# A change to a kernel

A Trainium2 kernel in raw Bass. Each change is traced through the code before it is run; then its result is given, and at the end why.

## The inputs

From the reference program:

~~~python
kernel_name = 'mk_gps_d1_gnn_r32_65b0d6'
~~~

The reference program's inputs, by name, type and shape:

~~~text
x: float32 [3125, 256]
src: int32 [53125]
dst: int32 [53125]
edge_weight: float32 [53125]
L0_gnn_W: float32 [256, 256]
L0_gnn_b: float32 [256]
L0_mix_Wqkv: float32 [768, 256]
L0_mix_ln1_g: float32 [256]
L0_mix_ln1_b: float32 [256]
L0_mix_W1: float32 [256, 256]
L0_mix_b1: float32 [256]
L0_mix_W2: float32 [256, 256]
L0_mix_b2: float32 [256]
L0_mix_ln2_g: float32 [256]
L0_mix_ln2_b: float32 [256]
L0_ffn_Wr: float32 [256, 8]
L0_ffn_br: float32 [8]
L0_ffn_W1: float32 [8, 256, 512]
L0_ffn_b1: float32 [8, 512]
L0_ffn_W2: float32 [8, 512, 256]
L0_ffn_b2: float32 [8, 256]
L0_ffn_gamma: float32 [256]
L0_ffn_beta: float32 [256]
~~~

## The kernel

This version passes the check below. Parts that the changes do not touch are left out, as marked.

~~~python
import concourse.bass as bass
from concourse import mybir
from contextlib import ExitStack, contextmanager
def gps_layer_program(nc, x, row, col, weight, gnn_wT, gnn_b, qkv_wT, ln1_g, ln1_b, mix_w1T, mix_b1,
                      mix_w2T, mix_b2, ln2_g, ln2_b, router_w, router_b, exp_w1, exp_b1, exp_w2, exp_b2,
                      ffn_g, ffn_b, out, xg_dram):
    f32, bf16, i32, u32 = mybir.dt.float32, mybir.dt.bfloat16, mybir.dt.int32, mybir.dt.uint32
    f32r = mybir.dt.float32r
    ALU, ACT, AX = mybir.AluOpType, mybir.ActivationFunctionType, mybir.AxisListType
    P = 128
    N, C = out.shape
    TILES = x.shape[0] // P
    PAIRS = TILES // 2
    LAST = N - (TILES - 1) * P
    H, HD = 8, C // 8
    HH = H // 2
    CC = C // P
    EPS_ATTN, EPS_LN = 1e-6, 1e-5
    NE, FF = exp_w1.shape[0], exp_w1.shape[2]
    FJ = FF // P
    TOPK = 2
    CAPACITY = float(-(-N * 5 // (4 * NE)))
    EK = row.shape[1]
    GC = 13
    NG = EK // GC
    LC = 64
    assert NG * GC == EK and NG % 4 == 0 and TILES + GC + (TILES * (P - 1)) // P <= LC
    HAND = 6
    HANDS = 3
    RC = HANDS * HAND
    ROUNDS = 2 * PAIRS
    COLS = -(-(EK + TILES - 1) // HAND) * HAND
    TAIL = COLS // HAND - ROUNDS * HANDS
    assert TAIL == 2 and COLS <= 512
    VE = P + HH
    NH = TOPK * FJ
    BLK = 2 * P
    UPS = 4
    NBLK = N // BLK
    EARLY = PAIRS // 2
    assert NBLK == PAIRS and NBLK % 2 == 0 and NH == 8
    ctx = ExitStack()
    with ctx:
        def sb(name, shape, dt=f32):
            return scope.enter_context(nc.sbuf_tensor(name, shape, dt))
        def sem(name):
            return ctx.enter_context(nc.semaphore(name))
        scope = ctx
        X = sb("X", [P, TILES * C])
        XN = sb("XN", [P, TILES * C])
        XS = sb("XS", [P, 2, C])
        ST = sb("ST", [P, TILES * 6])
        MV = sb("MV", [P, TILES, 2])
        SD = sb("SD", [P, TILES])
        RS = sb("RS", [P, TILES])
        NM = sb("NM", [P, TILES])
# ... lines 57 to 59 left out
        eps_ln = sb("eps_ln", [P, 1])
        ident = sb("ident", [P, P])
        iota = sb("iota", [P, P])
        iota_c = sb("iota_c", [P, COLS])
        ones = sb("ones", [P, P])
# ... lines 65 to 67 left out
        zeros = sb("zeros", [P, P])
        RW = sb("RW", [P, CC, NE])
        RB = sb("RB", [1, NE])
        mhalf = sb("mhalf", [P, 1])
        scope = ctx.enter_context(ExitStack())
# ... lines 73 to 91 left out
        SIX = sb("SIX", [P, COLS], i32)
        BID = sb("BID", [1, ROUNDS + 1, -(-RC // 4) * 4], i32)
        VX = sb("VX", [P, 2, CC, VE])
        scope = ctx.enter_context(ExitStack())
        EROW = sb("EROW", [P, EK], i32)
        ECOL = sb("ECOL", [P, EK], i32)
        EW = sb("EW", [P, EK])
# ... lines 99 to 111 left out
        scope = ctx.enter_context(ExitStack())
# ... lines 113 to 141 left out
        scope = sort_scope
        LH = sb("LH", [P, 4, GC, LC])
        AS = sb("AS", [P, 4, GC, P])
        OI = sb("OI", [P, 4, GC, P])
        LD = sb("LD", [P, GC, P])
        GSW = sb("GSW", [P, 2, P])
        GSP = sb("GSP", [P, 2, P])
        OJ = sb("OJ", [P, 2, COLS])
# ... lines 150 to 156 stand in the diff
        EXK = sb("EXK", [P, 2, C])
        KS = sb("KS", [P, 2, C])
# ... lines 159 to 169 left out
        ST2 = sb("ST2", [P, 2, 2, 6])
        MV2 = sb("MV2", [P, 2, 2, 2])
# ... lines 172 to 184 stand in the diff
        W1H = sb("W1H", [P, TOPK, CC, FF], f32r)
        W1L = sb("W1L", [P, TOPK, CC, FF], f32r)
        W2H = sb("W2H", [P, NH, C], f32r)
        W2L = sb("W2L", [P, NH, C], f32r)
        FB1 = sb("FB1", [P, TOPK, FJ])
        FB2 = sb("FB2", [P, TOPK, C])
        B2C = sb("B2C", [P, C])
# ... lines 192 to 195 left out
        ST3 = sb("ST3", [P, 2, 6])
        MV3 = sb("MV3", [P, 2, 2])
# ... lines 198 to 207 stand in the diff
        x_in = sem("x_in")
        w_in = sem("w_in")
# ... lines 210 to 237 left out
        as_ready = sem("as_ready")
# ... lines 239 to 242 left out
        oj_ready = [sem(f"oj_ready{j}") for j in range(2)]
        placed = [sem(f"placed{j}") for j in range(2)]
# ... lines 245 to 253 stand in the diff
        x_added = [sem(f"x_added{s}") for s in range(2)]
        a_xs = [sem(f"a_xs{s}") for s in range(2)]
# ... lines 256 to 281 left out
        var2 = sem("var2")
        sd2 = sem("sd2")
# ... lines 284 to 290 stand in the diff
        f_qh = sem("f_qh")
# ... lines 292 to 299 stand in the diff
        r_exp = sem("r_exp")
        topi_ready = sem("topi_ready")
        topw_ready = sem("topw_ready")
# ... lines 303 to 308 stand in the diff
        hl_ready = sem("hl_ready")
        down_done = [sem(f"down_done{s}") for s in range(2)]
        y_read = [sem(f"y_read{s}") for s in range(2)]
        w1_split = sem("w1_split")
        b2_ready = sem("b2_ready")
        res_ready = sem("res_ready")
        v3_ready = sem("v3_ready")
        rs3_ready = sem("rs3_ready")
# ... lines 317 to 340 stand in the diff
            def mark(self, ins):
                ins.then_inc(self.s, 1)
                self.n = self.n + 1
                self.local += 1
            def settle(self):
                self.eng.wait_ge(self.s, self.n)
            def link(self, ins):
                self.mark(ins)
                self.settle()
            @contextmanager
            def loop(self, trips, per, first=0):
                base = self.n
                with self.eng.Fori(first, first + trips) as i:
                    self.n, self.local = i * per + (base - first * per), 0
                    yield i
                    assert self.local == per, (self.local, per)
                self.n = base + trips * per
        @block.sync
        def _(sp):
# ... lines 360 to 368 left out
            sp.dma_start(L1G[:, :], ln1_g).then_inc(w_in, 16)
            sp.dma_start(L1B[:, :], ln1_b).then_inc(w_in, 16)
            for dst, src in ((B2R, mix_b2), (L2G, ln2_g), (L2B, ln2_b),
                             (FG, ffn_g), (FB, ffn_b), (GNB[:, :], gnn_b)):
                sp.dma_start(dst, src.to_broadcast([P, C])).then_inc(w_in, 16)
            sp.dma_start(B1C[:, :], mix_b1).then_inc(w_in, 16)
            sp.dma_start(RW[:, :, :], router_w.rearrange("(c p) o -> p c o", p=P)).then_inc(w_in, 16)
            sp.dma_start(RB[:, :], router_b).then_inc(w_in, 16)
            def store_xg(h, q, n=2):
                for s in range(n):
                    sp.wait_ge(xg_evac[s], 2 * h + (q + 1))
                sp.dma_start(xg_dram[bass.ds((4 * h + 2 * q) * P, n * P), :].rearrange("(t p) c -> p t c", p=P),
                             XGS[:, q, 0:n, :]).then_inc(xg_out[q], 16)
            with sp.Fori(0, PAIRS // 2) as h:
# ... lines 383 to 398 stand in the diff
            with sp.Fori(0, NBLK) as b:
                store_out(b, 0)
                store_out(b, 1)
            store_out(NBLK, 0, LAST)
            for s in range(2):
                sp.wait_ge(out_done[s], 16 * (NBLK + (s == 0)))
        @block.gpsimd
        def _(pool):
# ... lines 407 to 410 left out
            pool.tensor_copy(iota[:, :], iota_i[:, 0:P]).then_inc(iota_ready, 1)
# ... lines 412 to 450 left out
            with pool.Fori(0, TILES) as t:
                pool.tensor_tensor(X[:, tile(t)], X[:, tile(t)], L2B, ALU.add).then_inc(x_biased, 1)
            def columns_and_rows(i):
                for s in range(4):
                    pool.wait_ge(lh_ready, 4 * i + (s + 1))
                    if not first_of(i):
                        pool.wait_ge(grp_done, 4 * i + (s - 3))
                    pool.tensor_tensor(AS[:, s, :, LC:2 * LC], LH[:, s, :, :], per_chunk(EPC, i, s, LC), ALU.mult).then_inc(ap_ready, 1)
# ... lines 459 to 501 stand in the diff
                pool.wait_ge(v3_ready, n + 1)
# ... lines 503 to 518 stand in the diff
        def _(act):
            act.wait_ge(pool_const, 1)
            act.wait_ge(aggr_done, 1)
            act.activation(SD[:, :], MV[:, :, 1], ACT.Sqrt, bias=eps_ln[:, 0:1]).then_inc(std_ready, 1)
            act.wait_ge(rstd_ready, 1)
            def normalise(i, s):
                act.wait_ge(tp_done[s], i)
                act.wait_ge(xn_kept[s], i)
                act.activation(XS[:, s, :], X[:, tile(2 * i + s)], ACT.Identity, bias=NM[:, bass.ds(2 * i + s, 1)],
                               scale=RS[:, bass.ds(2 * i + s, 1)]).then_inc(xs_ready[s], 1)
            def xg_evacuate(h, q, s):
                act.wait_ge(g_done[s], 2 * h + (q + 1))
                act.wait_ge(xg_out[q], h * 16)
                act.copy(XGS[:, q, s, :], bank[1 + s][:, 0:C]).then_inc(xg_evac[s], 1)
# ... lines 533 to 615 left out
            def b_std(i, slots, m, var, sd):
                act.wait_ge(var, i + 1)
                act.activation(SD2[:, m, 0:len(slots)], MV2[:, m, 0:len(slots), 1], ACT.Sqrt, bias=eps_ln[:, 0:1]).then_inc(sd, 1)
            def b_normalise(i, slots):
                act.wait_ge(nm1, i + 1)
                act.wait_ge(x1tp, i)
                for s in slots:
                    act.activation(XS[:, s, :], TX[:, s, :], ACT.Identity, bias=NM2[:, s:s + 1],
                                   scale=RS2[:, 0, s:s + 1]).then_inc(x1_ready[s], 1)
            def b_hidden(i, slots):
# ... lines 626 to 630 left out
                for c in range(CC):
                    act.activation(XT[:, c, 0:len(slots), :], turned[:, :, c, :], ACT.Identity,
                                   bias=L1B[:, c:c + 1], scale=L1G[:, c:c + 1]).then_inc(x1t, 1)
# ... lines 634 to 656 left out
            b_std(PAIRS - 3, (0, 1), 1, var2, sd2)
            b_normalise(PAIRS - 1, (0, 1))
            b_hidden(PAIRS - 1, (0, 1))
            b_std(PAIRS - 2, (0, 1), 1, var2, sd2)
            b_std(PAIRS, (0,), 0, var1, sd1)
# ... lines 662 to 708 stand in the diff
            V = nc.vector
            def bcast(ap, shape):
                return ap.to_broadcast(shape)
# ... lines 712 to 723 stand in the diff
                chain.settle()
                return V.scalar_tensor_tensor(out=MV[:, lo:hi, 1], in0=nm, scalar=1.0 / C, in1=rs, op0=ALU.mult, op1=ALU.add)
            UN = 5
            assert TILES % UN == 0
            def tile_statistics(t, done):
                V.bn_stats(ST[:, bass.ds(t * 6, 6)], X[:, tile(t)]).then_inc(done, 1)
# ... lines 730 to 826 left out
            def slot_rank(g):
                at = lambda s: bass.ds((2 * g + s) * GC, GC)
                so_far = chain.n
                for s in range(2):
                    dve.wait_ge(rank_done[s], g + 1)
                    dve.wait_ge(dve_step, so_far - 1 + s)
                    V.tensor_tensor(PRD[:, s, :, :], bank[4 + s][:, 0:TILES * GC].rearrange("p (b k) -> p b k", k=GC),
                                    OH[:, :, at(s)], ALU.mult).then_inc(rank_read[s], 1)
                for s in range(2):
                    dve.wait_ge(rank_read[s], g + 1)
                    chain.mark(V.tensor_reduce(SLOT[:, at(s)], PRD[:, s, :, :].rearrange("p b k -> p k b"), AX.X, ALU.add))
            with chain.loop(NG // 2, 2) as g:
                slot_rank(g)
            chain.settle()
            chain.link(V.tensor_copy(SLOTI[:, :], SLOT[:, :]))
# ... lines 842 to 847 stand in the diff
            dve.wait_ge(lanes_ready, 1)
            def pair_operands(i, j):
                pair = (2 * j, 2 * j + 1)
                for s in pair:
                    if not first_of(i):
                        dve.wait_ge(ap_ready, 4 * i + (s - 3))
                    if not first_of(i):
                        dve.wait_ge(as_ready, 4 * i + (s - 3))
                    V.tensor_tensor(LH[:, s, :, :], per_row(LC), per_chunk(LCOL, i, s, LC), ALU.is_equal).then_inc(lh_ready, 1)
                for s in reversed(pair):
                    if not first_of(i):
                        dve.wait_ge(grp_done, 4 * i + (s - 3))
                    if s == pair[1]:
# ... lines 861 to 867 stand in the diff
            pair_operands(0, 1)
            with dve.Fori(1, NG // 4) as i:
# ... lines 870 to 875 left out
            V.tensor_scalar(SIX[:, :], SPI[:, :], 7, None, ALU.arith_shift_right).then_inc(slots_ready, 1)
            chain.settle()
            chain.link(V.tensor_copy(SLO[:, :], SLI[:, :]))
            def targets(r, cols=RC):
                _, base = nc.values_load_multi_w_load_instructions(
                    BID[0:1, bass.ds(r, 1), 0:cols].rearrange("p a c -> p (a c)"), engines=[mybir.EngineType.DVE],
                    min_val=0, max_val=(TILES - 1) * C,
                    skip_runtime_bounds_check_because="BID counts the buckets whose first column is at or before the "
# ... lines 884 to 887 left out
            def select(r, h, k):
                at = bass.ds(r * RC + (h * HAND + k), 1)
                V.tensor_scalar(SEL[:, k, :], iota[:, :], SLO[:, at], SW[:, at], ALU.is_equal, ALU.mult).then_inc(sel_ready[k % 2], 1)
            def add(base, r, h, k):
# ... lines 892 to 922 left out
            for c in range(CC):
                ins = V.tensor_tensor(KVM[:, c, :], bank[4][:, c * VE:(c + 1) * VE], hmask[:, :], ALU.mult)
# ... lines 925 to 970 left out
            def b_update(i, slots, r, h, k):
                n = len(slots)
                dve.wait_ge(sd2, i + 1)
                chain.link(V.reciprocal(RS2[:, 1, 0:n], SD2[:, 1, 0:n]))
                for s in range(2):
                    dve.wait_ge(x_added[s], nth(r, h, k + 1 - s))
                for s in slots:
                    dve.wait_ge(y_used[s], i + 1)
                    xt = X[:, tile(2 * i + s)]
                    chain.mark(V.scalar_tensor_tensor(out=xt, in0=TN[:, s, :], scalar=RS2[:, 1, s:s + 1], in1=xt,
                                                      op0=ALU.mult, op1=ALU.add))
                chain.settle()
# ... lines 983 to 1004 left out
            hand(base, ROUNDS, 0)
            b_update(PAIRS - 2, (0, 1), ROUNDS, 0, HAND)
            b_attend(PAIRS, (0,))
            b_out(PAIRS - 1, (0, 1))
# ... lines 1009 to 1089 stand in the diff
                    dve.wait_ge(gelu_done, b * NH + (n + 1))
                    V.tensor_tensor(HFL[:, par, n, 0:width], HF[:, s, 0:width], HFH[:, par, n, 0:width].bitcast(f32),
                                    ALU.subtract).then_inc(hl_ready, 1)
            def out_statistics(b, s):
                dve.wait_ge(down_done[s], b + 1)
                dve.wait_ge(res_ready, 4 * b + 2 * (s + 1))
                V.tensor_tensor(Y[:, s, :], bank[4 + s][:, 0:C], XN[:, tile(2 * b + s)], ALU.add).then_inc(y_read[s], 1)
                dve.wait_ge(y_read[s], b + 1)
                chain.mark(V.bn_stats(ST3[:, s, :], Y[:, s, :]))
                settle_for_aggr()
                chain.link(V.bn_aggr(MV3[:, s, :], ST3[:, s, :]))
                V.tensor_scalar(VE3[:, s:s + 1], MV3[:, s, 1:2], EPS_LN, None, ALU.add).then_inc(v3_ready, 1)
            def out_norm(b, s):
                chain.mark(V.scalar_tensor_tensor(out=YN[:, s, :], in0=Y[:, s, :], scalar=MV3[:, s, 0:1], in1=FG,
                                                  op0=ALU.subtract, op1=ALU.mult))
                dve.wait_ge(rs3_ready, 2 * b + (s + 1))
                dve.wait_ge(out_done[s], b * 16)
# ... lines 1107 to 1126 stand in the diff
        @block.tensor
        def _(pe):
            T = nc.tensor
            pe.wait_ge(gw_in, 16)
            pe.wait_ge(pool_const, 1)
            def transpose_tile(into, src):
                for c in range(CC):
                    ins = T.transpose(into[:, c * P:(c + 1) * P], src[:, c * P:(c + 1) * P], ident[:, :])
                return ins
# ... lines 1136 to 1165 left out
            def rank(g, s):
                G = 2 * g + s
                pe.wait_ge(rank_read[s], g)
                at = bass.ds(G * GC, GC)
# ... lines 1170 to 1311 left out
            hand(ROUNDS, 0)
            b_project(PAIRS - 1, (0, 1))
            hand(ROUNDS, 1, range(0, 2))
            b_transpose(PAIRS, (0,))
# ... lines 1316 to 1357 stand in the diff
                    ins = T.matmul(into, left, right, start=(m == 0), stop=(m == len(terms) - 1))
                return ins
            def up(b, n, width):
# ... lines 1361 to 1367 stand in the diff
            def down(b, par, u):
                if u == 0:
                    pe.wait_ge(hl_ready, b * NH + NH)
                pe.wait_ge(y_read[u], b)
# ... lines 1372 to 1390 stand in the diff
    import concourse.bacc as _bacc
# ... lines 1392 to 1421 left out
    for name, a in laid.items():
        a = _np.ascontiguousarray(a)
        arrays[f"in_{name}"] = a
        args.append(nc.dram_tensor(f"in_{name}", a.shape, _mybir.dt.from_np(a.dtype), kind="ExternalInput").ap())
    f32 = _mybir.dt.float32
    args.append(nc.dram_tensor("out_0", (n, c), f32, kind="ExternalOutput").ap())
    args.append(nc.dram_tensor("xg_rows", (tiles * 128, c), f32, kind="Internal").ap())
# ... lines 1429 to 1431 left out
~~~

## The check

Each version is built for the chip and then run in the instruction-level simulator with its race detector on. The run must end, and the outputs must be finite and agree with the reference within bounds. A version can fail by a data race, a semaphore race, a deadlock, NaN or inf, wrong values, a read of memory that it has not written, or a refusal by the build. The simulator fills memory that was never written with NaN and refuses most reads of bytes that still belong to an earlier tile.

## Change 1, to the kernel above

~~~diff
--- before.py
+++ after.py
@@ -150,7 +150,6 @@
         scope.close()
         scope = until_ffn
         QT = sb("QT", [P, CC, TILES * P])
-        IDXS = sb("IDXS", [P, HANDS, HAND], i32)
         RING = sb("RING", [P, RC, C])
         SEL = sb("SEL", [P, HAND, P])
         NK = sb("NK", [P, 2, C])
@@ -172,13 +171,15 @@
         SD2 = sb("SD2", [P, 2, 2])
         RS2 = sb("RS2", [P, 2, 2])
         HS = sb("HS", [P, CC, 2, P])
+        FB1A = sb("FB1A", [P, NE, FJ])
+        apart = sb("apart", [P, 400])
+        FW1A = sb("FW1A", [P, NE, CC, FF])
         scope.close()
         scope = ctx
         QH = sb("QH", [P, CC, TILES * P], f32r)
         QL = sb("QL", [P, CC, TILES * P], f32r)
-        MEANR = sb("MEANR", [1, C])
+        NMS = sb("NMS", [P, 1])
         MEAN = sb("MEAN", [P, CC])
-        NMS = sb("NMS", [P, 1])
         R = sb("R", [1, 12, NE])
         RI = sb("RI", [1, NE], u32)
         WB = sb("WB", [P, TOPK])
@@ -198,10 +199,7 @@
         VE3 = sb("VE3", [P, 2])
         RS3 = sb("RS3", [P, 2])
         scope = ctx.enter_context(ExitStack())
-        FW1 = sb("FW1", [P, TOPK, CC, FF])
         FW2 = sb("FW2", [P, NH, C])
-        scope.close()
-        scope = ctx
         HFH = sb("HFH", [P, 2, NH, BLK], f32r)
         HFL = sb("HFL", [P, 2, NH, BLK], f32r)
         bank = [ctx.enter_context(nc.psum_tensor(f"bank{n}", [P, 512], f32)) for n in range(8)]
@@ -245,9 +243,7 @@
         lanes_ready = sem("lanes_ready")
         table_done = sem("table_done")
         slots_ready = sem("slots_ready")
-        idx_first = sem("idx_first")
         x_biased = sem("x_biased")
-        idx_staged = [sem(f"idx_staged{h}") for h in range(HANDS)]
         gathered = [sem(f"gathered{h}") for h in range(HANDS)]
         sel_ready = [sem(f"sel_ready{s}") for s in range(2)]
         chunk_mm = [sem(f"chunk_mm{s}") for s in range(2)]
@@ -284,7 +280,7 @@
         b_done = sem("b_done")
         f_stats = sem("f_stats")
         f_var = sem("f_var")
-        f_rs = sem("f_rs")
+        f_sd = sem("f_sd")
         f_rstd = sem("f_rstd")
         f_xn = sem("f_xn")
         f_tp = sem("f_tp")
@@ -292,8 +288,6 @@
         f_ql = sem("f_ql")
         nm_summed = sem("nm_summed")
         mean_done = sem("mean_done")
-        mean_ready = sem("mean_ready")
-        mean_turned = sem("mean_turned")
         mean_col = sem("mean_col")
         logits_done = sem("logits_done")
         r_shift = sem("r_shift")
@@ -303,6 +297,8 @@
         wb_done = sem("wb_done")
         up_in = sem("up_in")
         down_in = sem("down_in")
+        b2_in = sem("b2_in")
+        fb1_ready = sem("fb1_ready")
         w2_scaled = sem("w2_scaled")
         up_done = sem("up_done")
         gelu_done = sem("gelu_done")
@@ -317,24 +313,29 @@
         yo_ready = [sem(f"yo_ready{s}") for s in range(2)]
         out_done = [sem(f"out_done{s}") for s in range(2)]
         WEIGHTS_IN = 16 * 14
-        BATCHES = ((0, 10), (10, 20), (20, TILES))
-        FBANK = (0, 1, 2, 7)
-        FDEEP = len(FBANK)
-        ROUTER_AT = (11, 13, 15)
-        LOW_BEFORE = (4, 8, 11, 14)
-        def batch_of(t):
-            return next(n for n, (lo, hi) in enumerate(BATCHES) if lo <= t < hi)
         block = ctx.enter_context(nc.Block())
         def tile(t):
             return bass.ds(t * C, C)
         def toks(t, n=P):
             return bass.ds(t * P, n)
+        BATCHES = ((0, 6), (6, 14), (14, 22), (22, TILES))
+        FT_SLOTS = [bank[n][:, 0:C] for n in range(4)] + [bank[n][:, C:2 * C] for n in range(4)] + \
+                   [bank[n][:, m * C:(m + 1) * C] for n in (6, 7) for m in range(2)]
+        AHEAD = len(FT_SLOTS)
+        FT_RING = 4
+        def turned_tile(t):
+            return FT_SLOTS[t] if t < AHEAD else FT_SLOTS[AHEAD - FT_RING + (t - AHEAD) % FT_RING]
+        def batch_of(t):
+            return next(n for n, (lo, hi) in enumerate(BATCHES) if lo <= t < hi)
+        def with_block(b):
+            return [t for t in (AHEAD + 2 * b, AHEAD + 2 * b + 1) if t < TILES]
+        iota_ps, ew_ps = bank[4][:, 0:P], bank[5][:, 0:EK]
         def first_of(i):
             return isinstance(i, int) and i == 0
         def per_chunk(m, i, s, n):
             return m[:, bass.ds((4 * i + s) * GC, GC)].rearrange("p (k o) -> p k o", o=1).to_broadcast([P, GC, n])
         def per_row(n):
-            return iota[:, 0:n].rearrange("p (o m) -> p o m", o=1).to_broadcast([P, GC, n])
+            return iota_ps[:, 0:n].rearrange("p (o m) -> p o m", o=1).to_broadcast([P, GC, n])
         class Chain:
             def __init__(self, eng, s):
                 self.eng, self.s, self.n, self.local = eng, s, 0, 0
@@ -383,16 +384,17 @@
                 store_xg(h, 0)
                 store_xg(h, 1)
             store_xg(PAIRS // 2, 0, n=1)
+            sp.wait_ge(slots_ready, 1)
+            sp.dma_start(FB1A[:, :, :], exp_b1.rearrange("e p j -> p e j")).then_inc(up_in, 16)
+            for e in range(NE):
+                sp.wait_ge(chunk_mm[0], (e + 1) * RC)
+                sp.dma_start(FW1A[:, e, :, :], exp_w1[e, :, :].rearrange("(c p) f -> p c f", p=P)).then_inc(up_in, 16)
             sp.wait_ge(topi_ready, 1)
-            chosen = []
-            for e in range(TOPK):
-                v = sp.value_load(RI[0:1, e:e + 1], min_val=0, max_val=NE - 1)
-                sp.dma_start(FW1[:, e, :, :], exp_w1[bass.ds(v, 1), :, :].rearrange("e (c p) f -> p (e c) f", p=P)).then_inc(up_in, 16)
-                sp.dma_start(FB1[:, e, :], exp_b1[bass.ds(v, 1), :, :].rearrange("e p j -> p (e j)")).then_inc(up_in, 16)
-                chosen.append(v)
+            chosen = [sp.value_load(RI[0:1, e:e + 1], min_val=0, max_val=NE - 1) for e in range(TOPK)]
             for e, v in enumerate(chosen):
                 sp.dma_start(FW2[:, e * FJ:(e + 1) * FJ, :], exp_w2[bass.ds(v, 1), :, :].rearrange("e (j p) d -> p (e j) d", p=P)).then_inc(down_in, 16)
-                sp.dma_start(FB2[:, e, :], exp_b2[bass.ds(v, 1), :].to_broadcast([P, C])).then_inc(down_in, 16)
+            for e, v in enumerate(chosen):
+                sp.dma_start(FB2[:, e, :], exp_b2[bass.ds(v, 1), :].to_broadcast([P, C])).then_inc(b2_in, 16)
             def store_out(b, s, rows=P):
                 sp.wait_ge(yo_ready[s], b + 1)
                 sp.dma_start(out[bass.ds((2 * b + s) * P, rows), :], YO[0:rows, s, :]).then_inc(out_done[s], 16)
@@ -459,43 +461,21 @@
             columns_and_rows(0)
             with pool.Fori(1, NG // 4) as i:
                 columns_and_rows(i)
-            GATHERED = 16 * HAND
-            def stage(r, h):
-                first = isinstance(r, int) and r == 0
-                if not first:
-                    pool.wait_ge(chunk_mm[1], r * (RC // 2) - (RC // 2 - (h + 1) * (HAND // 2)))
-                    pool.wait_ge(gathered[h], r * GATHERED)
-                pool.tensor_copy(IDXS[:, h, :], SIX[:, bass.ds(r * RC + h * HAND, HAND)]
-                                 ).then_inc(idx_first if first else idx_staged[h], 1 if first else GATHERED)
-            def gather(r, h):
-                first = isinstance(r, int) and r == 0
-                if first:
-                    pool.wait_ge(idx_first, h + 1)
-                else:
-                    pool.wait_ge(slots_ready, 1)
-                    pool.wait_ge(idx_staged[h], r * GATHERED)
-                for k in range(HAND):
-                    pool.indirect_dma_start(RING[:, h * HAND + k, :], None, xg_dram,
-                                            bass.IndirectOffsetOnAxis(ap=IDXS[:, h, k:k + 1], axis=0)
-                                            ).then_inc(gathered[h], 16)
+            def gather(c):
+                r, at = divmod(c, RC)
+                k = at % HAND
+                if r:
+                    pool.wait_ge(chunk_mm[k % 2], (c - RC) // 2 + 1)
+                pool.indirect_dma_start(RING[:, at, :], None, xg_dram,
+                                        bass.IndirectOffsetOnAxis(ap=SIX[:, c:c + 1], axis=0)
+                                        ).then_inc(gathered[at // HAND], 16)
             pool.wait_ge(slots_ready, 1)
             pool.wait_ge(xg_out[0], 16 * (PAIRS // 2 + 1))
             pool.wait_ge(xg_out[1], 16 * (PAIRS // 2))
-            for h in range(HANDS):
-                stage(0, h)
-            for h in range(HANDS):
-                gather(0, h)
-            with pool.Fori(1, ROUNDS) as r:
-                for h in range(HANDS):
-                    stage(r, h)
-                    gather(r, h)
-            for h in range(TAIL):
-                stage(ROUNDS, h)
-                gather(ROUNDS, h)
-            for n, (lo, hi) in enumerate(BATCHES):
-                pool.wait_ge(f_var, n + 1)
-                pool.tensor_tensor(RS[:, lo:hi], MV[:, lo:hi, 1], mhalf[:, 0:1].to_broadcast([P, hi - lo]), ALU.pow).then_inc(f_rs, 1)
+            for c in range(COLS):
+                gather(c)
             def residuals(t):
+                pool.wait_ge(f_tp, t + 1)
                 pool.tensor_tensor(XN[:, tile(t)], XN[:, tile(t)], B2C[:, :], ALU.add).then_inc(res_ready, 1)
                 pool.tensor_tensor(X[:, tile(t)], X[:, tile(t)], FB, ALU.add).then_inc(res_ready, 1)
             def rstd3(n, s):
@@ -503,16 +483,11 @@
                 pool.tensor_tensor(RS3[:, s:s + 1], VE3[:, s:s + 1], mhalf[:, :], ALU.pow).then_inc(rs3_ready, 1)
             pool.wait_ge(b2_ready, 1)
             pool.wait_ge(mean_done, 1)
-            pool.wait_ge(f_xn, TILES)
-            pool.wait_ge(f_tp, TILES)
             residuals(0)
             residuals(1)
-            with pool.Fori(0, PAIRS - 1) as b:
-                for s in range(2):
-                    residuals(2 * b + (s + 2))
-                    rstd3(2 * b + s, s)
-            residuals(TILES - 1)
-            rstd3(TILES - 3, 0)
+            for t in range(2, TILES):
+                residuals(t)
+                rstd3(t - 2, t % 2)
             rstd3(TILES - 2, 1)
             rstd3(TILES - 1, 0)
         @block.scalar
@@ -662,47 +637,59 @@
             b_std(PAIRS - 1, (0, 1), 1, var2, sd2)
             b_normalise(PAIRS, (0,))
             b_hidden(PAIRS, (0,))
-            b_std(PAIRS, (0,), 1, var2, sd2)
-            def ffn_normalise(t):
-                act.wait_ge(f_rstd, batch_of(t) + 1)
-                act.activation(XN[:, tile(t)], X[:, tile(t)], ACT.Identity, bias=NM[:, t:t + 1],
-                               scale=RS[:, t:t + 1]).then_inc(f_xn, 1)
-            def ffn_high(t):
-                act.wait_ge(f_tp, t + 1)
-                act.copy(QH[:, :, toks(t)], bank[FBANK[t % FDEEP]][:, 0:C].rearrange("p (c n) -> p c n", n=P)
-                         ).then_inc(f_qh, 1)
+            def ffn_deviation(n):
+                lo, hi = BATCHES[n]
+                act.wait_ge(f_var, n + 1)
+                act.activation(SD[:, lo:hi], MV[:, lo:hi, 1], ACT.Sqrt, bias=eps_ln[:, 0:1]).then_inc(f_sd, 1)
+            def ffn_normalise(ts):
+                for t in ts:
+                    act.wait_ge(f_rstd, batch_of(t) + 1)
+                    act.activation(XN[:, tile(t)], X[:, tile(t)], ACT.Identity, bias=NM[:, t:t + 1],
+                                   scale=RS[:, t:t + 1]).then_inc(f_xn, 1)
+            def ffn_high(ts):
+                for t in ts:
+                    act.wait_ge(f_tp, t + 1)
+                    act.copy(QH[:, :, toks(t)], turned_tile(t).rearrange("p (c n) -> p c n", n=P)).then_inc(f_qh, 1)
             def router_exp(n, width):
                 act.wait_ge(r_shift, n + 1)
                 act.activation(R[0:1, 11, 0:width], R[0:1, 10, 0:width], ACT.Exp).then_inc(r_exp, 1)
-            for t in range(FDEEP):
-                ffn_normalise(t)
-            for t in range(TILES):
-                ffn_high(t)
-                if t + FDEEP < TILES:
-                    ffn_normalise(t + FDEEP)
-                if t in ROUTER_AT:
-                    n = ROUTER_AT.index(t)
-                    router_exp(n, (NE, NE, TOPK)[n])
-            act.wait_ge(up_in, 16 * 2 * TOPK)
-            act.wait_ge(w1_split, 1)
-            def hidden(b, par, width=BLK):
-                for n in range(NH):
+            ffn_deviation(0)
+            b_std(PAIRS, (0,), 1, var2, sd2)
+            ffn_normalise(range(0, 6))
+            ffn_deviation(1)
+            ffn_high(range(0, 4))
+            ffn_normalise(range(6, 8))
+            ffn_deviation(2)
+            ffn_normalise(range(8, 10))
+            ffn_high(range(4, 6))
+            ffn_deviation(3)
+            act.activation(R[0:1, 1, 4:5], zeros[0:1, 0:1], ACT.Exp)
+            ffn_high(range(6, 8))
+            ffn_normalise(range(10, 12))
+            router_exp(0, NE)
+            ffn_high(range(8, 10))
+            router_exp(1, NE)
+            router_exp(2, TOPK)
+            act.activation(R[0:1, 1, 5:6], zeros[0:1, 0:1], ACT.Gelu)
+            ffn_high(range(10, AHEAD))
+            act.wait_ge(fb1_ready, 1)
+            def hidden(b, ns, width=BLK):
+                par = b % 2
+                for n in ns:
                     s = n % UPS
                     act.wait_ge(up_done, b * NH + (n + 1))
-                    if not first_of(b) or n >= UPS:
+                    if b or n >= UPS:
                         act.wait_ge(hl_ready, b * NH + (n + 1 - UPS))
-                    if n == 0 and not (isinstance(b, int) and b < 2):
+                    if n == 0 and b >= 2:
                         act.wait_ge(down_done[0], b - 1)
                         act.wait_ge(down_done[1], b - 1)
                     for into in (HF[:, s, 0:width], HFH[:, par, n, 0:width]):
                         ins = act.activation(into, bank[s][:, 0:width], ACT.Gelu, bias=FB1[:, n // FJ, n % FJ:n % FJ + 1])
                     ins.then_inc(gelu_done, 1)
-            hidden(0, 0)
-            hidden(1, 1)
-            with act.Fori(1, NBLK // 2) as j:
-                hidden(2 * j, 0)
-                hidden(2 * j + 1, 1)
-            hidden(NBLK, 0, P)
+            for b in range(NBLK + 1):
+                ffn_normalise(with_block(b))
+                hidden(b, range(NH), BLK if b < NBLK else P)
+                ffn_high(with_block(b))
         @block.vector
         def _(dve):
             chain = Chain(dve, dve_step)
@@ -712,12 +699,12 @@
             def settle_for_aggr():
                 chain.settle()
                 V.memset(carrier[0:1, 0:1], 0.0)
-            def mean_and_variance(lo=0, hi=TILES, eps=0.0):
+            def mean_and_variance(lo=0, hi=TILES):
                 st = ST[:, :].rearrange("p (t k) -> p k t", k=6)[:, :, lo:hi]
                 sd, rs, nm = SD[:, lo:hi], RS[:, lo:hi], NM[:, lo:hi]
                 chain.mark(V.tensor_tensor(sd, st[:, 1, :], st[:, 4, :], ALU.add))
                 chain.mark(V.tensor_tensor(rs, st[:, 1, :], st[:, 4, :], ALU.subtract))
-                chain.mark(V.scalar_tensor_tensor(out=nm, in0=st[:, 2, :], scalar=C * eps, in1=st[:, 5, :], op0=ALU.add, op1=ALU.add))
+                chain.mark(V.tensor_tensor(nm, st[:, 2, :], st[:, 5, :], ALU.add))
                 chain.settle()
                 chain.mark(V.tensor_scalar(MV[:, lo:hi, 0], sd, 0.5, None, ALU.mult))
                 chain.mark(V.scalar_tensor_tensor(out=rs, in0=rs, scalar=0.25, in1=rs, op0=ALU.mult, op1=ALU.mult))
@@ -842,6 +829,8 @@
             chain.mark(V.tensor_scalar(TMPI[:, :], SLOTI[:, :], 7, None, ALU.arith_shift_right))
             chain.mark(V.tensor_scalar(SLOTI[:, :], SLOTI[:, :], P - 1, None, ALU.bitwise_and))
             chain.settle()
+            chain.mark(V.tensor_copy(iota_ps, iota[:, :]))
+            chain.mark(V.tensor_copy(ew_ps, EW[:, :]))
             chain.mark(V.tensor_copy(LCOL[:, :], TMPI[:, :]))
             V.tensor_copy(LANE[:, :], SLOTI[:, :]).then_inc(lanes_ready, 1)
             chain.settle()
@@ -861,7 +850,7 @@
                         V.tensor_tensor(OI[:, s, :, :], per_row(P), per_chunk(LANE, i, s, P), ALU.is_equal).then_inc(oi_ready[s], 1)
                 for s in pair:
                     dve.wait_ge(lh_ready, 4 * i + (s + 1))
-                    V.tensor_tensor(AS[:, s, :, 0:LC], LH[:, s, :, :], per_chunk(EW, i, s, LC), ALU.mult).then_inc(as_ready, 1)
+                    V.tensor_tensor(AS[:, s, :, 0:LC], LH[:, s, :, :], per_chunk(ew_ps, i, s, LC), ALU.mult).then_inc(as_ready, 1)
                 dve.wait_ge(placed[j], i)
                 V.tensor_scalar(OJ[:, j, :], iota_c[:, :], JPAIR[:, bass.ds(2 * i + j, 1)], None, ALU.is_equal).then_inc(oj_ready[j], 1)
             pair_operands(0, 0)
@@ -1009,81 +998,96 @@
             b_x1(PAIRS, (0,))
             hand(base, ROUNDS, 1, final=True)
             b_update(PAIRS - 1, (0, 1), ROUNDS, 1, HAND)
+            def batch_statistics(lo, hi):
+                for t in range(lo, hi):
+                    tile_statistics(t, f_stats)
             def batch_variance(n):
                 lo, hi = BATCHES[n]
                 dve.wait_ge(f_stats, hi)
-                mean_and_variance(lo, hi, EPS_LN).then_inc(f_var, 1)
+                mean_and_variance(lo, hi).then_inc(f_var, 1)
             def batch_rstd(n):
                 lo, hi = BATCHES[n]
-                dve.wait_ge(f_rs, n + 1)
+                dve.wait_ge(f_sd, n + 1)
+                chain.link(V.reciprocal(RS[:, lo:hi], SD[:, lo:hi]))
                 V.scalar_tensor_tensor(out=NM[:, lo:hi], in0=MV[:, lo:hi, 0], scalar=-1.0, in1=RS[:, lo:hi],
                                        op0=ALU.mult, op1=ALU.mult).then_inc(f_rstd, 1)
-            def low_part(t):
-                dve.wait_ge(f_qh, t + 1)
-                V.tensor_tensor(QL[:, :, toks(t)], bank[FBANK[t % FDEEP]][:, 0:C].rearrange("p (c n) -> p c n", n=P),
-                                QH[:, :, toks(t)].bitcast(f32), ALU.subtract).then_inc(f_ql, 1)
-            low_done = 0
-            def low_parts(upto):
-                nonlocal low_done
-                for t in range(low_done, upto):
-                    low_part(t)
-                low_done = max(low_done, upto)
-            for t in range(*BATCHES[0]):
-                tile_statistics(t, f_stats)
+            def low_parts(ts):
+                for t in ts:
+                    dve.wait_ge(f_qh, t + 1)
+                    V.tensor_tensor(QL[:, :, toks(t)], turned_tile(t).rearrange("p (c n) -> p c n", n=P),
+                                    QH[:, :, toks(t)].bitcast(f32), ALU.subtract).then_inc(f_ql, 1)
+            batch_statistics(0, 6)
             batch_variance(0)
             b_out(PAIRS, (0,))
             batch_rstd(0)
-            for t in range(*BATCHES[1]):
-                tile_statistics(t, f_stats)
+            batch_statistics(6, 12)
+            b_update(PAIRS, (0,), ROUNDS, 1, HAND)
+            batch_statistics(12, 14)
             batch_variance(1)
-            b_update(PAIRS, (0,), ROUNDS, 1, HAND)
-            for t in range(*BATCHES[2]):
-                tile_statistics(t, f_stats)
+            batch_statistics(14, 18)
             batch_rstd(1)
+            batch_statistics(18, 22)
             batch_variance(2)
-            low_parts(2)
+            batch_statistics(22, TILES)
             batch_rstd(2)
+            batch_variance(3)
+            low_parts(range(0, 2))
+            batch_rstd(3)
             dve.wait_ge(f_rstd, len(BATCHES))
             V.tensor_reduce(NMS[:, :], NM[:, 0:TILES - 1], AX.X, ALU.add).then_inc(nm_summed, 1)
-            low_parts(LOW_BEFORE[0])
+            low_parts(range(2, 4))
             dve.wait_ge(mean_done, 1)
-            V.tensor_scalar(MEANR[:, :], bank[3][0:1, 0:C], 1.0 / N, None, ALU.mult).then_inc(mean_ready, 1)
-            dve.wait_ge(mean_turned, 1)
-            V.tensor_copy(MEAN[:, :], bank[4][:, 0:CC]).then_inc(mean_col, 1)
+            V.tensor_scalar(MEAN[:, :], bank[4][:, 0:CC], 1.0 / N, None, ALU.mult).then_inc(mean_col, 1)
             dve.wait_ge(logits_done, 1)
             chain.link(V.tensor_tensor(R[0:1, 0, :], bank[5][0:1, 0:NE], RB[:, :], ALU.add))
-            def softmax(src, dst, width, n):
-                chain.link(V.tensor_reduce(R[0:1, 1, 0:1], src, AX.X, ALU.max))
-                V.tensor_scalar(R[0:1, 10, 0:width], src, R[0:1, 1, 0:1], None, ALU.subtract).then_inc(r_shift, 1)
-                low_parts(LOW_BEFORE[n])
+            chain.link(V.tensor_reduce(R[0:1, 1, 0:1], R[0:1, 0, :], AX.X, ALU.max))
+            V.tensor_scalar(R[0:1, 10, :], R[0:1, 0, :], R[0:1, 1, 0:1], None, ALU.subtract).then_inc(r_shift, 1)
+            def over_sum(dst, width, n):
                 dve.wait_ge(r_exp, n)
                 chain.link(V.tensor_reduce(R[0:1, 1, 1:2], R[0:1, 11, 0:width], AX.X, ALU.add))
                 chain.link(V.reciprocal(R[0:1, 1, 2:3], R[0:1, 1, 1:2]))
                 return V.tensor_scalar(dst, R[0:1, 11, 0:width], R[0:1, 1, 2:3], None, ALU.mult)
-            chain.link(softmax(R[0:1, 0, :], R[0:1, 2, :], NE, 1))
+            chain.link(over_sum(R[0:1, 2, :], NE, 1))
             chain.link(V.tensor_scalar(R[0:1, 3, :], R[0:1, 2, :], float(N), 1.0, ALU.mult, ALU.max))
             chain.link(V.reciprocal(R[0:1, 4, :], R[0:1, 3, :]))
             chain.link(V.tensor_scalar(R[0:1, 5, :], R[0:1, 4, :], CAPACITY, 1.0, ALU.mult, ALU.min))
             chain.link(V.tensor_tensor(R[0:1, 6, :], R[0:1, 2, :], R[0:1, 5, :], ALU.mult))
-            chain.link(softmax(R[0:1, 6, :], R[0:1, 7, :], NE, 2))
-            chain.link(V.max(R[0:1, 8, :], R[0:1, 7, :]))
-            V.max_index(RI[0:1, :], R[0:1, 8, :], R[0:1, 7, :]).then_inc(topi_ready, 1)
-            softmax(R[0:1, 8, 0:TOPK], R[0:1, 9, 0:TOPK], TOPK, 3).then_inc(topw_ready, 1)
-            low_parts(TILES)
-            dve.wait_ge(up_in, 16 * 2 * TOPK)
-            chain.link(V.tensor_copy(W1H[:, :, :, :], FW1[:, :, :, :]))
-            V.tensor_tensor(W1L[:, :, :, :], FW1[:, :, :, :], W1H[:, :, :, :].bitcast(f32), ALU.subtract).then_inc(w1_split, 1)
-            dve.wait_ge(wb_done, 1)
-            chain.link(V.tensor_copy(WB[:, :], bank[6][:, 0:TOPK]))
-            dve.wait_ge(down_in, 16 * 2 * TOPK)
-            chain.link(V.tensor_scalar(B2C[:, :], FB2[:, 0, :], WB[:, 0:1], None, ALU.mult))
-            V.scalar_tensor_tensor(out=B2C[:, :], in0=FB2[:, 1, :], scalar=WB[:, 1:2], in1=B2C[:, :],
-                                   op0=ALU.mult, op1=ALU.add).then_inc(b2_ready, 1)
+            chain.link(V.max(R[0:1, 8, :], R[0:1, 6, :]))
+            V.max_index(RI[0:1, :], R[0:1, 8, :], R[0:1, 6, :]).then_inc(topi_ready, 1)
+            V.tensor_scalar(R[0:1, 10, :], R[0:1, 8, :], R[0:1, 8, 0:1], None, ALU.subtract).then_inc(r_shift, 1)
+            dve.wait_ge(topi_ready, 1)
+            dve.wait_ge(up_in, 16 * (NE + 1))
+            _, chosen = nc.values_load_multi_w_load_instructions(
+                RI[0:1, 0:TOPK], engines=[mybir.EngineType.DVE], min_val=0, max_val=NE - 1,
+                skip_runtime_bounds_check_because="RI holds places of the NE experts that max_index found")
+            w1 = lambda e: FW1A[:, bass.ds(chosen[e], 1), :, :].rearrange("p e c f -> p (e c f)")
+            flat1 = lambda m, e: m[:, e, :, :].rearrange("p c f -> p (c f)")
+            def low_w1(e):
+                return V.tensor_tensor(flat1(W1L, e), w1(e), flat1(W1H, e).bitcast(f32), ALU.subtract)
+            chain.mark(V.tensor_copy(flat1(W1H, 0), w1(0)))
+            chain.link(over_sum(R[0:1, 7, :], NE, 2))
+            V.tensor_scalar(R[0:1, 10, 0:TOPK], R[0:1, 7, 0:TOPK], R[0:1, 7, 0:1], None, ALU.subtract).then_inc(r_shift, 1)
+            low_w1(0).then_inc(w1_split, 1)
             for e in range(TOPK):
-                chain.mark(V.tensor_scalar(FW2[:, e * FJ:(e + 1) * FJ, :], FW2[:, e * FJ:(e + 1) * FJ, :], WB[:, e:e + 1], None, ALU.mult))
-            chain.settle()
-            chain.link(V.tensor_copy(W2H[:, :, :], FW2[:, :, :]))
-            V.tensor_tensor(W2L[:, :, :], FW2[:, :, :], W2H[:, :, :].bitcast(f32), ALU.subtract).then_inc(w2_scaled, 1)
+                ins = V.tensor_copy(FB1[:, e, :], FB1A[:, bass.ds(chosen[e], 1), :].rearrange("p e j -> p (e j)"))
+            ins.then_inc(fb1_ready, 1)
+            over_sum(R[0:1, 9, 0:TOPK], TOPK, 3).then_inc(topw_ready, 1)
+            chain.link(V.tensor_copy(flat1(W1H, 1), w1(1)))
+            low_w1(1).then_inc(w1_split, 1)
+            def scale_w2():
+                dve.wait_ge(wb_done, 1)
+                chain.link(V.tensor_copy(WB[:, :], bank[4][:, C:C + TOPK]))
+                dve.wait_ge(down_in, 16 * TOPK)
+                for e in range(TOPK):
+                    chain.mark(V.tensor_scalar(FW2[:, e * FJ:(e + 1) * FJ, :], FW2[:, e * FJ:(e + 1) * FJ, :], WB[:, e:e + 1], None, ALU.mult))
+                chain.settle()
+                chain.link(V.tensor_copy(W2H[:, :, :], FW2[:, :, :]))
+                V.tensor_tensor(W2L[:, :, :], FW2[:, :, :], W2H[:, :, :].bitcast(f32), ALU.subtract).then_inc(w2_scaled, 1)
+            def mix_b2():
+                dve.wait_ge(b2_in, 16 * TOPK)
+                chain.link(V.tensor_scalar(B2C[:, :], FB2[:, 0, :], WB[:, 0:1], None, ALU.mult))
+                V.scalar_tensor_tensor(out=B2C[:, :], in0=FB2[:, 1, :], scalar=WB[:, 1:2], in1=B2C[:, :],
+                                       op0=ALU.mult, op1=ALU.add).then_inc(b2_ready, 1)
             def split_hidden(b, par, ns, width=BLK):
                 for n in ns:
                     s = n % UPS
@@ -1107,20 +1111,31 @@
                 chain.settle()
                 V.scalar_tensor_tensor(out=YO[:, s, :], in0=YN[:, s, :], scalar=RS3[:, s:s + 1], in1=X[:, tile(2 * b + s)],
                                        op0=ALU.mult, op1=ALU.add).then_inc(yo_ready[s], 1)
-            def out_step(b, par, before=True, width=BLK):
-                split_hidden(b + 1, par, range(0, 4), width)
-                if before:
-                    out_norm(b - 1, 1)
+            def out_step(b, width=BLK):
+                nxt = (b + 1) % 2
+                split_hidden(b + 1, nxt, range(0, 4), width)
+                out_norm(b - 1, 1)
                 out_statistics(b, 0)
-                split_hidden(b + 1, par, range(4, 8), width)
+                low_parts(with_block(b + 1))
+                split_hidden(b + 1, nxt, range(4, 8), width)
                 out_norm(b, 0)
                 out_statistics(b, 1)
-            split_hidden(0, 0, range(NH))
-            out_step(0, 1, before=False)
-            with chain.loop(NBLK // 2 - 1, 12) as j:
-                out_step(2 * j + 1, 0)
-                out_step(2 * j + 2, 1)
-            out_step(NBLK - 1, 0, width=P)
+            low_parts(range(4, 6))
+            split_hidden(0, 0, range(0, 4))
+            low_parts(range(6, 8))
+            split_hidden(0, 0, range(4, 8))
+            scale_w2()
+            low_parts(range(8, AHEAD))
+            low_parts(with_block(0))
+            split_hidden(1, 1, range(0, 4))
+            mix_b2()
+            split_hidden(1, 1, range(4, 8))
+            low_parts(with_block(1))
+            out_statistics(0, 0)
+            out_norm(0, 0)
+            out_statistics(0, 1)
+            for b in range(1, NBLK):
+                out_step(b, BLK if b + 1 < NBLK else P)
             out_norm(NBLK - 1, 1)
             out_statistics(NBLK, 0)
             out_norm(NBLK, 0)
@@ -1316,42 +1331,36 @@
             hand(ROUNDS, 1, range(2, 6))
             b_hidden(PAIRS, (0,))
             b_project(PAIRS, (0,))
-            def ffn_transpose(t):
-                pe.wait_ge(f_xn, t + 1)
-                if t >= FDEEP:
-                    pe.wait_ge(f_ql, t - FDEEP + 1)
-                transpose_tile(bank[FBANK[t % FDEEP]], XN[:, tile(t)]).then_inc(f_tp, 1)
+            def ffn_transpose(ts):
+                for t in ts:
+                    pe.wait_ge(f_xn, t + 1)
+                    if t >= AHEAD:
+                        pe.wait_ge(f_ql, t - FT_RING + 1)
+                    transpose_tile(turned_tile(t), XN[:, tile(t)]).then_inc(f_tp, 1)
             def scaled_sum(n):
                 lo, hi = BATCHES[n]
                 pe.wait_ge(f_rstd, n + 1)
                 for t in range(lo, hi):
                     rows = P if t < TILES - 1 else LAST
-                    T.matmul(bank[3][0:1, 0:C], RS[0:rows, t:t + 1], X[0:rows, tile(t)], start=(t == 0), stop=False)
+                    for c in range(CC):
+                        T.matmul(bank[4][:, c:c + 1], X[0:rows, bass.ds(t * C + c * P, P)], RS[0:rows, t:t + 1],
+                                 start=False, stop=False, skip_group_check=True)
+            T.matmul(bank[4][:, 0:CC], zeros[:, :], iota_c[:, 0:CC], start=True, stop=False)
             scaled_sum(0)
-            for t in range(4):
-                ffn_transpose(t)
+            ffn_transpose(range(0, 4))
             scaled_sum(1)
+            ffn_transpose(range(4, 6))
             scaled_sum(2)
+            scaled_sum(3)
+            T.matmul(bank[4][:, 0:CC], ones[0:LAST, :], NM[0:LAST, TILES - 1:TILES].to_broadcast([LAST, CC]), start=False, stop=False, skip_group_check=True)
             pe.wait_ge(nm_summed, 1)
-            T.matmul(bank[3][0:1, 0:C], NMS[:, :], ones[:, 0:1].to_broadcast([P, C]), start=False, stop=False)
-            ins = T.matmul(bank[3][0:1, 0:C], NM[0:LAST, TILES - 1:TILES], ones[0:LAST, 0:1].to_broadcast([LAST, C]), start=False, stop=True)
-            ins.then_inc(mean_done, 1)
-            for t in range(4, 8):
-                ffn_transpose(t)
-            pe.wait_ge(mean_ready, 1)
-            for c in range(CC):
-                ins = T.matmul(bank[4][:, c:c + 1], MEANR[0:1, c * P:(c + 1) * P], ones[0:1, 0:1], start=True, stop=True)
-            ins.then_inc(mean_turned, 1)
+            T.matmul(bank[4][:, 0:CC], ones[:, :], NMS[:, 0:1].to_broadcast([P, CC]), start=False, stop=True).then_inc(mean_done, 1)
+            ffn_transpose(range(6, 8))
             pe.wait_ge(mean_col, 1)
             for c in range(CC):
                 ins = T.matmul(bank[5][0:1, 0:NE], MEAN[:, c:c + 1], RW[:, c, :], start=(c == 0), stop=(c == CC - 1))
             ins.then_inc(logits_done, 1)
-            for t in range(8, TILES):
-                ffn_transpose(t)
-            pe.wait_ge(topw_ready, 1)
-            T.matmul(bank[6][:, 0:TOPK], ones[0:1, :], R[0:1, 9, 0:TOPK], start=True, stop=True).then_inc(wb_done, 1)
-            pe.wait_ge(w1_split, 1)
-            pe.wait_ge(f_ql, TILES)
+            ffn_transpose(range(8, AHEAD))
             def products(into, pairs):
                 terms = [term for lh, ll, rh, rl in pairs for term in ((ll, rh), (lh, rl), (lh, rh))]
                 for m, (left, right) in enumerate(terms):
@@ -1361,7 +1370,9 @@
                 s = n % UPS
                 e, j = divmod(n, FJ)
                 f, at = slice(j * P, (j + 1) * P), bass.ds(b * BLK, width)
-                if not first_of(b) or n >= UPS:
+                if n == 0:
+                    pe.wait_ge(f_ql, min(2 * b + 2, TILES) if b else 4)
+                if b or n >= UPS:
                     pe.wait_ge(gelu_done, b * NH + (n + 1 - UPS))
                 products(bank[s][:, 0:width], [(W1H[:, e, c, f], W1L[:, e, c, f], QH[:, c, at], QL[:, c, at])
                                                    for c in range(CC)]).then_inc(up_done, 1)
@@ -1372,19 +1383,26 @@
                 rows = slice(u * P, (u + 1) * P)
                 products(bank[4 + u][:, 0:C], [(HFH[:, par, n, rows], HFL[:, par, n, rows], W2H[:, n, :], W2L[:, n, :])
                                                for n in range(NH)]).then_inc(down_done[u], 1)
-            def block_step(b, par, width=BLK):
+            def ups(b, ns):
+                for n in ns:
+                    up(b, n, BLK if b < NBLK else P)
+            pe.wait_ge(w1_split, 1)
+            ups(0, range(0, FJ))
+            pe.wait_ge(topw_ready, 1)
+            T.matmul(bank[4][:, C:C + TOPK], ones[0:1, :], R[0:1, 9, 0:TOPK], start=True, stop=True).then_inc(wb_done, 1)
+            pe.wait_ge(w1_split, TOPK)
+            ups(0, range(FJ, NH))
+            ffn_transpose(with_block(0))
+            ups(1, range(NH))
+            ffn_transpose(with_block(1))
+            pe.wait_ge(w2_scaled, 1)
+            down(0, 0, 0)
+            down(0, 0, 1)
+            for b in range(1, NBLK):
                 for u in range(2):
-                    for n in range(u * NH // 2, (u + 1) * NH // 2):
-                        up(b + 1, n, width)
-                    down(b, par, u)
-            for n in range(NH):
-                up(0, n, BLK)
-            pe.wait_ge(w2_scaled, 1)
-            with pe.Fori(0, NBLK // 2 - 1) as j:
-                block_step(2 * j, 0)
-                block_step(2 * j + 1, 1)
-            block_step(NBLK - 2, 0)
-            block_step(NBLK - 1, 1, P)
+                    ups(b + 1, range(u * NH // 2, (u + 1) * NH // 2))
+                    down(b, b % 2, u)
+                ffn_transpose(with_block(b + 1))
             down(NBLK, 0, 0)
 def kernel(**inputs):
     import numpy as _np
~~~

### Trace

1. The hunks in order.
 - Buffers: IDXS goes. FB1A, `apart` and FW1A join the scope that closes before QH. MEANR and FW1 go; FW2's scope stays open before HFH and HFL.
 - Semaphores: idx_first, idx_staged, f_rs, mean_ready and mean_turned go; f_sd, b2_in and fb1_ready come.
 - Constants: four BATCHES, FT_SLOTS (twelve half-bank places in banks 0 to 3, 6 and 7), FT_RING 4, iota_ps in bank 4, ew_ps in bank 5.
 - SP: loads all experts' first weights early.
 - Pool: gathers unrolled straight from SIX; residuals wait on f_tp.
 - ACT: square roots for the deviation, and an unrolled hidden loop mixed with ffn_high.
 - DVE: statistics batches, the router rewritten, low_parts spread among blocks.
 - PE: the mean accumulated in bank 4, transposes spread among blocks.

2. Sizes. `bank[n][:, C:2 * C]` in a 512-wide bank gives C = 256 at most, and BLK = 256. With C = 256, CC = 2. `NH == 8` gives FJ = 4 and FF = 512. TILES is odd, a multiple of 5, above 22 by the batches; PAIRS = NBLK is even. TILES = 25 fits, with PAIRS 12, ROUNDS 24 and COLS 444. AHEAD = 12, and with_block(0) is tiles 12 and 13.

3. Overlay. FW1A has 2048·NE elements of 4 bytes per NE unit split as CC·FF = 1024, so 4096 bytes per expert. It lies in a scope closed before QH, W1H and HFH are placed, so it shares bytes with some of them. Which ones depends on left-out buffers, and the total cannot be formed. The pad `apart` shows that the placement was chosen. This stays open.

4. Gathers. `gather(18)` waits `chunk_mm[0]` ≥ 1, and c = 19 waits `chunk_mm[1]` ≥ 1. c = 443 has k = 5 and waits (425)//2+1 = 213, which chunk 425 supplies. Each ring place is refilled only after its chunk's matmul. The removed idx_staged waits guarded IDXS, which is gone; SIX is whole after `slots_ready`. The consumer's gathered wait is left out.

5. Early weights. up_in reaches 16·(NE+1), which DVE waits for. The largest chunk_mm wait is NE·18; for NE = 8 that is 144 of 222. No cycle.

6. Router values. R8 now holds the sorted R6, R11 its shifted exponentials, and R7 their softmax in sorted order. That equals the earlier top list when all NE values are in the eight places, so NE = 8. `R[0:1, 9, 0:TOPK]` then follows as before. r_shift and r_exp alternate 1, 2, 3 on both sides, so each rewrite of R10 and R11 is ordered. ACT's dummy writes at R[0:1, 1, 4:6] touch no byte DVE uses.

7. Mean. The zero matmul opens CC columns of bank 4. Then come X against RS per chunk, then NM for the last tile and NMS for the rest. It sums to the same mean, scaled by 1/N in MEAN. M is 128 and the free size 1 or 2, which is legal. The opening matmul has no wait before it: does something in bank 4 still await a read? The preceding b_project and hand banks are left out, so this cannot be closed.

8. Deadlock in the prologue. DVE: variance(0), b_out, rstd(0) on f_sd 1. ACT gives deviation(0) before its b_std. ffn_deviation(2) waits f_var 3, which follows rstd(1) and needs only f_sd 2. ffn_deviation(3) waits f_var 4, after rstd(2) on f_sd 3. These advance.

9. Deadlock in the loop. PE ffn_transpose(12) waits f_ql 9. DVE reaches low_parts(8, 12) after scale_w2, which needs wb_done, issued by PE before ups(0, 4..7). In out_step(1), low_parts(16, 17) waits f_qh 18. ACT gives that after hidden(2), whose last wait is hl_ready 20, met by split_hidden(2, 0..3). PE reaches transposes 16 and 17 after down(1), which needs y_read 1 from out_statistics(0, ·). At b = 11, ups(12) waits f_ql 25, met since block 6. Pool's last residual waits f_tp 25, met by with_block(6). No cycle.

10. New PSUM operands. iota_ps is written by tensor_copy before `chain.settle()` and read by DVE as the only PSUM input beside LCOL or LANE. ew_ps is read beside LH in SBUF. Both are fp32, so the operands are legal. Whether the sort's PE groups use banks 4 and 5 is left out.

11. Half-bank slots. Tile 0 is `bank[0][:, 0:C]` and tile 4 is `bank[0][:, C:2 * C]`. The Trainium skill, page "PSUM — Partial Sum Buffer", states that two engines on one bank and quadrant at once collide, even on disjoint columns, and that two reads collide too. Is PE's write of tile 4 ordered after the reads of tile 0? `if t >= AHEAD:` guards the only f_ql wait, so transpose 4 waits f_xn 5 and, through scaled_sum(1), f_rstd 2. ACT's `ffn_high(range(0, 4))` comes after `ffn_deviation(1)`, the source of f_rstd 2, and nothing makes PE wait for it. DVE's `low_parts(range(0, 2))` is later still, after variance(3). Bank 0 can therefore be written by PE while ACT or DVE reads it.

12. The same with up. up(0, 0) waits `f_ql` ≥ 4 and w1_split 1, then writes `bank[0][:, 0:256]`. DVE reads tile 4 from bank 0's upper half in `low_parts(range(4, 6))`, which stands after `low_w1(1).then_inc(w1_split, 1)`. That very increment releases PE's `ups(0, range(FJ, NH))`, whose n = 4 writes bank 0 once gelu_done is 1. Hidden(0, 0) on ACT also reads bank 0 then. So DVE's read of tile 4 stands beside PE's write and ACT's read of bank 0 with nothing between them. Tiles 5 to 7 meet this in banks 1 to 3.

13. The ring. Tiles 12 and 13 share bank 6. Transpose 13 waits f_ql 10, not the read of tile 12, so ACT's copy of 12 may meet PE's write of 13. The bytes are disjoint in every such pair; the bank is not.

14. Does the earlier code show such a pair? There FBANK gave each tile its own bank, and PE waited `f_ql` ≥ t − 3 before reusing one; up waited for all f_ql. The change removed exactly that order.

15. Weighing. Values, counts and waits close, and bytes within the printed banks are ordered. What remains is one bank used by PE, ACT and DVE with no order, at steps 11 to 13, with step 12 released by the same increment that precedes the read. The unguarded bank 4 opening and the FW1A overlay, both possible and both undecided by the printed lines, would be races too. The forecast is a race reported as a PSUM bank conflict. Doubt remains because every byte range is disjoint, so a checker that compares bytes alone would let it through.

Verdict before the run: it fails with a data race (chance of passing: 42 in 100).

### Result

The version failed with a data race.

~~~text
PsumBankConflict: PSUM bank conflict (core 0): PE WRITE(bank0) and the earlier Activation READ(bank0) both use PSUM bank 0, partitions 0-31, and nothing orders them: the earlier instruction is Activation instruction #690 and engine PE is only synchronized with Activation instructions through #689.
Prior Instruction I-2915 : ACT TensorCopy wait:S[f_tp]>=1 out=[dt.float32r@QH_set:[[6400, 128], [3200, 2], [1, 128]]] in=[dt.float32@bank0_set:[[512, 128], [1, 256]]]  update:S[f_qh]++1
Current Instruction I-7106 :  PE Matmult wait:S[f_xn]>=5 out=[dt.float32@bank0_set+256:[[512, 128], [1, 128]]] in=[dt.float32@ident_set:[[128, 128], [1, 128]], dt.float32@XN_set+1024:[[6400, 128], [1, 128]]] start_tensor_calc=True stop_tensor_calc=True is_transpose=True tile_size=(128, 128) tile_position=(0, 0) 
~~~

## Trying a fix

Step 11 found it: PE's I-7106, waiting `f_xn` 5, writes tile 4 at bank0+256, while Activation's I-2915, `f_tp` 1, reads tile 0 from bank 0. Activation #690 remains unordered, since PE has only #689. Steps 12 and 13 name the same slip, also mended here.

~~~diff
--- before.py
+++ after.py
@@ -328,4 +328,6 @@
         def batch_of(t):
             return next(n for n, (lo, hi) in enumerate(BATCHES) if lo <= t < hi)
+        def bank_whole(t):
+            return t + 1 if t < 2 * FT_RING else min((t | 1) + 1, TILES)
         def with_block(b):
             return [t for t in (AHEAD + 2 * b, AHEAD + 2 * b + 1) if t < TILES]
@@ -649,5 +651,5 @@
             def ffn_high(ts):
                 for t in ts:
-                    act.wait_ge(f_tp, t + 1)
+                    act.wait_ge(f_tp, bank_whole(t))
                     act.copy(QH[:, :, toks(t)], turned_tile(t).rearrange("p (c n) -> p c n", n=P)).then_inc(f_qh, 1)
             def router_exp(n, width):
@@ -1014,5 +1016,5 @@
             def low_parts(ts):
                 for t in ts:
-                    dve.wait_ge(f_qh, t + 1)
+                    dve.wait_ge(f_qh, bank_whole(t))
                     V.tensor_tensor(QL[:, :, toks(t)], turned_tile(t).rearrange("p (c n) -> p c n", n=P),
                                     QH[:, :, toks(t)].bitcast(f32), ALU.subtract).then_inc(f_ql, 1)
@@ -1121,7 +1123,6 @@
                 out_norm(b, 0)
                 out_statistics(b, 1)
-            low_parts(range(4, 6))
+            low_parts(range(4, 8))
             split_hidden(0, 0, range(0, 4))
-            low_parts(range(6, 8))
             split_hidden(0, 0, range(4, 8))
             scale_w2()
@@ -1335,6 +1336,6 @@
                 for t in ts:
                     pe.wait_ge(f_xn, t + 1)
-                    if t >= AHEAD:
-                        pe.wait_ge(f_ql, t - FT_RING + 1)
+                    if FT_RING <= t < 2 * FT_RING or t >= AHEAD:
+                        pe.wait_ge(f_ql, bank_whole(t - FT_RING))
                     transpose_tile(turned_tile(t), XN[:, tile(t)]).then_inc(f_tp, 1)
             def scaled_sum(n):
@@ -1372,5 +1373,5 @@
                 f, at = slice(j * P, (j + 1) * P), bass.ds(b * BLK, width)
                 if n == 0:
-                    pe.wait_ge(f_ql, min(2 * b + 2, TILES) if b else 4)
+                    pe.wait_ge(f_ql, min(2 * b + 2, TILES) if b else 2 * FT_RING)
                 if b or n >= UPS:
                     pe.wait_ge(gelu_done, b * NH + (n + 1 - UPS))
~~~

Transposes 4 to 7 now follow the reads of tiles 0 to 3, and block 0's `up` follows `f_ql` 8. From tile 8 each pair in a bank is written, copied and subtracted in turn. Moving `low_parts` for tiles 6 and 7 before `split_hidden` avoids a deadlock; the other new waits name work issued earlier. The risk is the FW1A overlay or another later fault that the first stop hid. Chance of passing: 77 in 100.

The patched version failed with a data race.

~~~text
RaceCondition: Single-core race (core 0)
WRITE(FW2) without proper synchronization with prior op WRITE(FB1A) that updates up_in to 16, but this WRITE only waited on up_in >= 0. Both are SDMA packets (numbered per (queue, engine) ring, over the whole run, in the order their producers registered them): prior is packets on HWDGE queue of SP (qSPDynamicHW) engines 0,1,2,3,4,5,6,7,8,9,10,11,12,13,14,15 (#32 on engine 0); current is packets on HWDGE queue of SP (qSPDynamicHW) engines 0,1,2,3,4,5,6,7,8,9,10,11,12,13,14,15 (#42 on engine 0): same ring (engine 0), but no packet from #32 up to (not including) #42 carries DMB or WB, and a bit o [cut]
[cut]
~~~

### A second try, on top of the first

The bank conflict is gone, and a fault that it hid now shows. The current write is SP's `FW2` load, #42 on engine 0; the prior one is the `FB1A` load, #32, which lifts `up_in` to 16. The change keeps `FW2`'s scope open over bytes of the closed scope holding `FB1A`, `apart` and `FW1A`. SP waits only for `topi_ready`, so its known `up_in` is 0, and one ring does not order two writes. The rest of the message is cut. The repair supplies both the landing, `up_in` at 16 * (NE + 1), and DVE's reads: the `FB1` copies and `low_w1(1)`, after which `w1_split` is 2. `fb1_ready` would cover the reads of `FB1A` but not `low_w1(1)`'s read of `FW1A`, and whether `FW2` also reaches `FW1A` rests on left-out lines; the wait for `w1_split` covers both.

~~~diff
--- before.py
+++ after.py
@@ -394,4 +394,6 @@
             sp.wait_ge(topi_ready, 1)
             chosen = [sp.value_load(RI[0:1, e:e + 1], min_val=0, max_val=NE - 1) for e in range(TOPK)]
+            sp.wait_ge(up_in, 16 * (NE + 1))
+            sp.wait_ge(w1_split, TOPK)
             for e, v in enumerate(chosen):
                 sp.dma_start(FW2[:, e * FJ:(e + 1) * FJ, :], exp_w2[bass.ds(v, 1), :, :].rearrange("e (j p) d -> p (e j) d", p=P)).then_inc(down_in, 16)
~~~

SP issues `FW2` only after all NE + 1 early loads have landed and DVE has read both buffers. DVE reaches `w1_split` 2 without needing `down_in` or `b2_in`, so no cycle arises. `HFH` is first written after `f_ql` 8, which follows `low_w1(1)` on DVE. The block loop's bank order and its waits have not yet been reached by a run, and a further hidden fault there is the main doubt. Chance of passing: 74 in 100.

The patched version passed the check.

The run confirms both tries together. The patch cures the overlay; it was not run on a chip. "SP waits only for `topi_ready`" is false: SP also waits for `slots_ready` and `chunk_mm[0]`, neither of which orders the early loads' landing. Preferring `w1_split` to `fb1_ready` guesses at left-out lines. `FW2`'s load can no longer run beside DVE's split, and `up(0, 0)`, through `f_ql` 8, can no longer start at `w1_split` 1. No run tested the hunks alone.

## Why change 1 failed

The first rule, from the message and the skill's PSUM page, goes by bank and 32-partition quadrant: disjoint columns do not help. The earlier kernel gave each of its four live tiles a whole bank and waited for f_ql ≥ t − 3 before reuse, and `up` waited for all of f_ql. By that page a chip would be harmed if the accesses overlap: PSUM_COLLISION, status 1004, wrong read data.

The second rule is for buffers that share bytes: a write into the later one must be ordered after the earlier load's landing, here shown by its semaphore, and after every reader of it. Before the change there was no early load of all experts. `FW1` and `FW2` stood side by side in one scope and `FB1` was loaded in its own place, so those loads shared no bytes and needed no order among themselves.

The trace in hindsight. The forecast of a data race was right. Step 11 decided it and names the reported pair.

False: step 3, "2048·NE elements": FW1A has CC·FF·NE = 1024·NE per partition.

The extra pairs of steps 12 and 13 follow from the code, though no run reported them. No step names the pairs 8 and 9, and 10 and 11, which share banks 6 and 7; the first try orders them as well.

Step 3 left the overlay open, and the second run showed a real race there, between the loads of `FB1A` and `FW2`. Steps 4, 7 and 10 left points to unprinted lines. No hunk touches the unwaited opening of bank 4, and the patched version passes the simulator with it.

To carry over. When a change packs two tiles into halves of one PSUM bank, check that every two accesses by different engines to one bank and quadrant are ordered, in either direction, reads against reads included; disjoint columns order nothing. When it also moves a load early into a closed scope, check that every later write over those bytes, by DMA or by an engine, is ordered after that load and after its readers.
